# A change to a kernel

A Trainium2 kernel in Tile. Each change is traced through the code before it is run; then its result is given, and at the end why.

## The inputs

From the reference program:

~~~python
kernel_name = 'mk_flamingo_gated_d2_seqx_r4_57d6a2'
~~~

The reference program's inputs, by name, type and shape:

~~~text
x: float32 [8, 512, 512]
ctx_2048: float32 [8, 64, 512]
mask_BxS2_bk0: bool [8, 64]
g_xattn: float32 [2]
g_ffn: float32 [2]
L0_xattn_Wq: float32 [512, 512]
L0_xattn_Wg: float32 [512, 512]
L0_xattn_bg: float32 [512]
L0_xattn_Wkv: float32 [1024, 512]
L0_xattn_Wo: float32 [512, 512]
L0_ffn_proj1: float32 [2048, 512]
L0_ffn_proj1_bias: float32 [2048]
L0_ffn_proj2: float32 [512, 2048]
L0_ffn_proj2_bias: float32 [512]
L0_ffn_gate_w: float32 [512, 8]
L1_ffn_gate_weight: float32 [32, 512]
L1_ffn_gate_up_proj: float32 [32, 384, 512]
L1_ffn_down_proj: float32 [32, 512, 192]
L1_ffn_merge_groups: int32 [32]
L1_ffn_dominant_experts: int32 [8]
~~~

## The kernel

This version passes the check below.

~~~python
import math
from contextlib import ExitStack
import concourse.bass as bass
import concourse.tile as tile
from concourse import mybir
from concourse._compat import with_exitstack
from concourse.bass import ds, ts
from concourse.masks import make_identity
F32 = mybir.dt.float32
I32 = mybir.dt.int32
U8 = mybir.dt.uint8
BF16 = mybir.dt.bfloat16
AF = mybir.ActivationFunctionType
ALU = mybir.AluOpType
AX = mybir.AxisListType
PSUM = bass.MemoryType.PSUM
P = 128
B, S, D = 8, 512, 512
M = 64
NT = S // P
NC = D // P
HD = 32
DFF = 2048
NF = DFF // P
E, G, I = 32, 8, 192
NJ = G * I // P
LN_EPS = 1e-5
ATT_EPS = 1e-6
NEG = 1e30
H2 = 256
@with_exitstack
def flamingo_kernel(
    ctx: ExitStack,
    tc: tile.TileContext,
    x: bass.AP,
    ctx_in: bass.AP,
    mask: bass.AP,
    g_xattn: bass.AP,
    g_ffn: bass.AP,
    wq: bass.AP,
    wg: bass.AP,
    bg: bass.AP,
    wkv: bass.AP,
    wo: bass.AP,
    p1: bass.AP,
    b1: bass.AP,
    p2: bass.AP,
    b2: bass.AP,
    router: bass.AP,
    gu: bass.AP,
    dn: bass.AP,
    mg: bass.AP,
    de: bass.AP,
    out: bass.AP,
):
    nc = tc.nc
    stack = ctx.enter_context
    const = stack(tc.tile_pool(name="const", bufs=1))
    work = stack(tc.tile_pool(name="work", bufs=2))
    small = stack(tc.tile_pool(name="small", bufs=2))
    dram = stack(tc.tile_pool(name="dram", bufs=1, space=bass.MemoryType.DRAM))
    phase = ExitStack()
    awork = phase.enter_context(tc.tile_pool(name="attention", bufs=1))
    first = ExitStack()
    start = first.enter_context(tc.tile_pool(name="start", bufs=1))
    ps = phase.enter_context(tc.tile_pool(name="ps", bufs=4, space=PSUM))
    kvp = first.enter_context(tc.tile_pool(name="kvp", bufs=2, space=PSUM))
    bank = {"ps": ps}
    def psum(name):
        return bank["ps"].tile([P, 512], F32, tag="ps", name=name)
    def acc_bank(name):
        return bank["acc"].tile([P, 2, H2], F32, tag="acc", name=name)
    def temp(name):
        return work.tile([P, 512], F32, tag="t2", name=name, bufs=8)
    def halves(t):
        return t.rearrange("p (n t) -> p n t", t=H2)
    RING = 16
    def ring(name):
        return work.tile([P, 2, H2], F32, tag="ring", name=name, bufs=RING)
    xs = {}
    between = {
        (ph, b): dram.tile([P, NT, D], F32, tag=f"x_{ph}_{b}", name=f"x_{ph}_{b}")
        for ph in ("ff0", "ff1")
        for b in range(B)
    }
    def load_x(ph, b):
        t = work.tile([P, NT, D], F32, tag="x", name=f"x_{ph}{b}", bufs=3)
        if ph == "xa0":
            src = x[ts(b, S), :].rearrange("(t p) d -> p t d", p=P)
        else:
            src = between[ph, b]
        nc.sync.dma_start(out=t, in_=src)
        xs[ph, b] = t
    stores = []
    def flush():
        while stores:
            store_x(*stores.pop(0))
    def store_x(ph, b):
        t = xs.pop((ph, b))
        if ph == "ff1":
            for i in range(NT):
                nc.sync.dma_start(out=out[ds(b * S + i * P, P), :], in_=t[:, i, :])
        else:
            nc.sync.dma_start(out=between[{"xa0": "ff0", "ff0": "ff1"}[ph], b], in_=t)
    ctx_pairs = [start.tile([P, D], F32, tag=f"ctx{n}", name=f"ctx2_{n}") for n in range(B // 2)]
    w_kv = {}
    def load_ctx(pair):
        nc.sync.dma_start(out=ctx_pairs[pair], in_=ctx_in[ts(pair, P), :])
    def load_kv(what, at):
        for c in range(NC):
            t = ring(f"w_{what}{c}").rearrange("p n f -> p (n f)")
            nc.sync.dma_start(out=t, in_=wkv[ts(c, P), at : at + D])
            w_kv[what, c] = t
    load_ctx(0)
    load_kv("k", 0)
    load_x("xa0", 0)
    load_ctx(1)
    load_kv("v", D)
    load_ctx(2)
    load_ctx(3)
    ident = const.tile([P, P], F32, tag="ident", name="ident")
    make_identity(nc, ident)
    heads = awork.tile([P, HD], F32, tag="heads", name="heads")
    nc.vector.memset(heads, 0.0)
    for h in range(P // HD):
        nc.vector.memset(heads[ts(h, HD), ts(h, 8)], 1.0)
    neg_half = const.tile([P, NT], F32, tag="neg_half", name="neg_half")
    nc.vector.memset(neg_half, -0.5)
    bg_sb = const.tile([P, NC], F32, tag="bg", name="bg_sb")
    for c in range(NC):
        nc.gpsimd.dma_start(out=bg_sb[ts(c, HD), :], in_=bg.rearrange("(h e) c -> c e h", e=HD)[c])
    bg_half = const.tile([P, NC], F32, tag="bgh", name="bg_half")
    nc.vector.tensor_scalar(bg_half, bg_sb, 0.5, None, ALU.mult)
    gates_in = const.tile([P, 4], F32, tag="gates_in", name="gates_in")
    nc.gpsimd.dma_start(out=gates_in[:, 0:2], in_=g_xattn.partition_broadcast(P))
    nc.gpsimd.dma_start(out=gates_in[:, 2:4], in_=g_ffn.partition_broadcast(P))
    gates = const.tile([P, 4], F32, tag="gates", name="gates")
    nc.scalar.activation(gates, gates_in, AF.Tanh)
    gates_half = const.tile([P, 4], F32, tag="gates_half", name="gates_half")
    nc.vector.tensor_scalar(gates_half, gates, 0.5, None, ALU.mult)
    gate_xa0, gate_xa1, gate_ff0 = gates_half[:, 0:1], gates[:, 1:2], gates[:, 2:3]
    gate_ff1 = gates_half[:, 3:4]
    def combining(eng, w, gate):
        sub = ALU.subtract
        if gate is not None:
            for t in w[0:4]:
                eng.tensor_scalar(t, t, gate, None, ALU.mult)
                yield
        eng.tensor_tensor(w[5], w[3], w[1], sub)
        yield
        eng.tensor_tensor(w[1], w[1], w[0], sub)
        yield
        eng.tensor_tensor(w[4], w[3], w[1], sub)
        yield
        eng.tensor_tensor(w[6], w[2], w[4], sub)
        yield
    def combine(eng, w, gate):
        for _ in combining(eng, w, gate):
            pass
    def open_attention(name):
        t = awork.tile([P, 7, 2, H2], F32, tag=name, name=name)
        return [t[:, k] for k in range(7)]
    w_q, w_g, w_o = (open_attention(n) for n in ("w_q", "w_g", "w_o"))
    for half in range(2):
        for j in range(2):
            rows = wq.rearrange("(c p) f -> p c f", p=P)
            nc.sync.dma_start(out=w_q[2 * half + j], in_=rows[:, ts(half, 2), ts(j, H2)])
    raw_g = []
    for c in range(NC):
        raw_g.append(ring(f"raw_g{c}").rearrange("p n f -> p (n f)"))
        nc.sync.dma_start(out=raw_g[c], in_=wg[ts(c, P), :])
    rows = wo.rearrange("(c h e) f -> c h e f", c=NC, h=NC)
    for j in range(2):
        for h in range(NC):
            for c in range(NC):
                nc.sync.dma_start(
                    out=w_o[2 * (h // 2) + j][ts(c, HD), h % 2, :], in_=rows[c, h][:, ts(j, H2)]
                )
    load_x("xa0", 1)
    def order_gate():
        for c in range(NC):
            t = raw_g[c].rearrange("p (c h e) -> p h c e", c=NC, h=NC)
            for j in range(2):
                dst = w_g[2 * (c // 2) + j][:, c % 2, :].rearrange("p (h c e) -> p h c e", h=2, c=NC)
                nc.scalar.copy(dst, t[:, ts(j, 2)])
        combine(nc.gpsimd, w_g, None)
        combine(nc.gpsimd, w_o, gate_xa0)
    store = {
        (ph, kind, i, q): dram.tile([P, 2, H2], F32, tag=f"{ph}_{kind}{i}_{q}", name=f"{ph}_{kind}{i}_{q}")
        for ph, kind, n in (("ff0", "up", 4), ("ff0", "down", 4), ("ff1", "up", 6), ("ff1", "down", 3))
        for i in range(n)
        for q in range(7)
    }
    picked = []
    def pick_experts():
        for g in range(G):
            picked.append(nc.sync.value_load(de_sb[0:1, g : g + 1], min_val=0, max_val=E - 1))
    def pieces(lo, hi, cut):
        at = lo
        while at < hi:
            end = min(hi, (at // I + 1) * I, (at // cut + 1) * cut)
            yield at // I, at, end
            at = end
    def raw_p1(t, i):
        src = p1.rearrange("(c p) f -> p c f", p=P)
        for half in range(2):
            for j in range(2):
                nc.sync.dma_start(
                    out=t[2 * half + j],
                    in_=src[:, ts(half, 2), DFF // 2 * j + H2 * i : DFF // 2 * j + H2 * (i + 1)],
                )
    def raw_p2(t, i):
        src = p2.rearrange("(c p) f -> p c f", p=P)
        for half in range(2):
            for j in range(2):
                c = NF // 2 * half + 2 * i
                nc.sync.dma_start(out=t[2 * half + j], in_=src[:, c : c + 2, ts(j, H2)])
    def raw_gu(t, i):
        for g, lo, hi in pieces(H2 * i, H2 * (i + 1), H2):
            for j in range(2):
                at = j * I + lo - g * I
                for half in range(2):
                    nc.sync.dma_start(
                        out=t[2 * half + j][:, :, lo - H2 * i : hi - H2 * i],
                        in_=gu[ds(picked[g], 1), ts(half, H2), at : at + hi - lo].rearrange(
                            "o (c p) f -> p (o c) f", p=P
                        ),
                    )
    def raw_dn(t, i):
        for g, lo, hi in pieces(512 * i, 512 * (i + 1), P):
            c = lo // P - 4 * i
            for j in range(2):
                nc.sync.dma_start(
                    out=t[2 * (c // 2) + j][lo % P : (hi - 1) % P + 1, c % 2, :],
                    in_=dn[ds(picked[g], 1), lo - g * I : hi - g * I, ts(j, H2)].rearrange(
                        "o i h -> (o i) h"
                    ),
                )
    def build_weights(ph, tile7):
        todo = {
            "ff0": (("up", raw_p1, 4, None), ("down", raw_p2, 4, gate_ff0)),
            "ff1": (("up", raw_gu, 6, None), ("down", raw_dn, 3, gate_ff1)),
        }[ph]
        todo = [(kind, raw, i, gate) for kind, raw, n, gate in todo for i in range(n)]
        def load(kind, raw, i, gate):
            t = tile7(f"{ph}_{kind}{i}")
            raw(t, i)
            return t
        t = load(*todo[0])
        yield
        for n, (kind, raw, i, gate) in enumerate(todo):
            following = load(*todo[n + 1]) if n + 1 < len(todo) else None
            yield from combining(nc.gpsimd, t, gate)
            for q in range(7):
                nc.sync.dma_start(out=store[ph, kind, i, q], in_=t[q])
            yield
            t = following
    def normed(ph, b, tag):
        xb = xs[ph, b]
        xnT = work.tile([P, NC, S], F32, tag="xnT", name=f"xnT_{tag}")
        mv = small.tile([P, NT, 2], F32, tag="mv", name=f"mv_{tag}")
        for t in range(NT):
            st = small.tile([P, 6], F32, tag="st", name=f"st_{tag}_{t}")
            nc.vector.bn_stats(st, xb[:, t, :])
            nc.vector.bn_aggr(mv[:, t, :], st)
        var = small.tile([P, NT], F32, tag="var", name=f"var_{tag}")
        nc.vector.tensor_scalar(var, mv[:, :, 1], LN_EPS, None, ALU.add)
        rstd = small.tile([P, NT], F32, tag="rstd", name=f"rstd_{tag}")
        nc.gpsimd.tensor_tensor(rstd, var, neg_half, ALU.pow)
        if ph == "xa0":
            yield
        for t in range(NT):
            xn = work.tile([P, D], F32, tag="xn", name=f"xn_{tag}_{t}")
            nc.vector.tensor_scalar(
                xn, xb[:, t, :], mv[:, t, 0:1], rstd[:, t : t + 1], ALU.subtract, ALU.mult
            )
            pt = psum(f"pt_{tag}_{t}").rearrange("p (c q) -> p c q", q=P)
            for c in range(NC):
                nc.tensor.transpose(pt[:, c, :], xn[:, ts(c, P)], ident)
            nc.scalar.copy(xnT[:, :, ts(t, P)], pt)
            yield
        return xnT
    blocks = {}
    kv = {}
    def keys_values():
        ctxT, k, v = {}, {}, {}
        def transposed(pair):
            pt = psum(f"pctx_{pair}").rearrange("p (c q) -> p c q", q=P)
            for c in range(NC):
                nc.tensor.transpose(pt[:, c, :], ctx_pairs[pair][:, ts(c, P)], ident)
            ctxT[pair] = start.tile([P, NC, P], F32, tag="ctxT", name=f"ctxT_{pair}", bufs=2)
            nc.scalar.copy(ctxT[pair], pt)
        def projected(pair):
            pk, pv = psum(f"pk_{pair}"), psum(f"pv_{pair}")
            for p, what in ((pk, "k"), (pv, "v")):
                for c in range(NC):
                    nc.tensor.matmul(
                        p, lhsT=ctxT[pair][:, c, :], rhs=w_kv[what, c], start=c == 0, stop=c == NC - 1
                    )
            k[pair] = start.tile([P, D], F32, tag="k", name=f"k_{pair}", bufs=2)
            features(k[pair], pk, f"k_{pair}")
            v[pair] = start.tile([P, NC, P + HD], F32, tag="v", name=f"v_{pair}", bufs=2)
            nc.gpsimd.memset(v[pair][:, :, P : P + HD], 1.0)
            nc.scalar.copy(v[pair][:, :, 0:P], pv.rearrange("p (c q) -> p c q", q=P))
        def summed(pair):
            p = [kvp.tile([P, NC, H2], F32, tag="kv", name=f"pkv_{2 * pair + r}") for r in range(2)]
            for c in range(NC):
                for r in range(2):
                    rows = ts(r, M)
                    nc.tensor.matmul(
                        p[r][:, c, 0 : P + HD],
                        lhsT=k[pair][rows, ts(c, P)],
                        rhs=v[pair][rows, c, :],
                        start=True,
                        stop=True,
                    )
            for r in range(2):
                b = 2 * pair + r
                summary = awork.tile([P, NC, HD], F32, tag=f"summary{b}", name=f"summary_{b}")
                for h in range(NC):
                    nc.scalar.copy(summary[ts(h, HD)], p[r][ts(h, HD), :, ts(h, HD)])
                ksum = awork.tile([P, NC, HD], F32, tag=f"ksum{b}", name=f"ksum_{b}")
                nc.vector.tensor_tensor(
                    ksum, p[r][:, :, P : P + HD], heads.unsqueeze(1).to_broadcast([P, NC, HD]), ALU.mult
                )
                kv[b] = summary, ksum
        transposed(0)
        yield
        for pair in range(B // 2):
            if pair + 1 < B // 2:
                transposed(pair + 1)
            projected(pair)
            yield
            if pair:
                summed(pair - 1)
            yield
        summed(B // 2 - 1)
        yield
    def features(dst, src, tag):
        shape = [P, *src.shape[1:]]
        e = temp(f"fe_{tag}")
        if len(shape) == 3:
            e = halves(e)
        nc.scalar.activation(e, src, AF.Relu, scale=-1.0)
        nc.scalar.activation(e, e, AF.Exp, scale=-1.0)
        nc.vector.scalar_tensor_tensor(dst, src, 0.0, e, ALU.max, ALU.add)
    def prep_xa0(b):
        xnT = yield from normed("xa0", b, f"xa0_{b}")
        yield "last"
        blocks["xa0", b] = xnT, token_combinations("xa0", b, xnT)
    def token_combinations(ph, b, xnT):
        s = work.tile([P, 4, 2, H2], F32, tag="S", name=f"S_{ph}_{b}", bufs=1)
        a11, a12 = xnT[:, 0:2, 0:H2], xnT[:, 2:4, 0:H2]
        a21, a22 = xnT[:, 0:2, H2:S], xnT[:, 2:4, H2:S]
        nc.vector.tensor_tensor(s[:, 0], a21, a22, ALU.add)
        nc.vector.tensor_tensor(s[:, 1], s[:, 0], a11, ALU.subtract)
        nc.vector.tensor_tensor(s[:, 2], a11, a21, ALU.subtract)
        nc.vector.tensor_tensor(s[:, 3], a12, s[:, 1], ALU.subtract)
        return s
    def prep_ff0(b):
        yield
        xnT = yield from normed("ff0", b, f"ff0_{b}")
        xb = xs["ff0", b]
        for t in range(NT):
            nc.gpsimd.tensor_tensor(xb[:, t, :], xb[:, t, :], b2_sb, ALU.add)
        yield "last"
        blocks["ff0", b] = xnT, token_combinations("ff0", b, xnT)
    def cross_attention(b):
        xb = xs["ff1", b]
        c2 = hpool.tile([P, D], F32, tag="ctx", name=f"ctxd_{b}", bufs=2)
        for h in range(2):
            nc.gpsimd.dma_start(out=c2[ts(h, M), :], in_=ctx_in[ts(b, M), :])
        maskf = small.tile([P, M], F32, tag="maskf", name=f"maskf_{b}")
        nc.vector.tensor_copy(maskf, mask_sb[:, ts(b, M)])
        shift = small.tile([P, M], F32, tag="shift", name=f"shift_{b}")
        nc.vector.tensor_scalar(shift, maskf, 1.0, NEG, ALU.subtract, ALU.mult)
        gate = small.tile([P, 1], F32, tag="gate", name=f"gate_{b}")
        nc.vector.reduce_max(gate, maskf, AX.X)
        nc.vector.tensor_scalar(gate, gate, gate_xa1, None, ALU.mult)
        pt = psum(f"pctxd_{b}").rearrange("p (c q) -> p c q", q=P)
        for c in range(NC):
            nc.tensor.transpose(pt[:, c, 0:M], c2[0:M, ts(c, P)], ident[0:M, 0:M])
        ctxT = hpool.tile([P, NC, M], F32, tag="ctxdT", name=f"ctxdT_{b}", bufs=1)
        nc.scalar.copy(ctxT, pt[:, :, 0:M])
        xnT = yield from normed("ff1", b, f"xa1_{b}")
        psc = psum(f"psc_{b}")[:, 0 : NT * M].rearrange("p (t m) -> p t m", m=M)
        for t in range(NT):
            for c in range(NC):
                nc.tensor.matmul(
                    psc[:, t, :],
                    lhsT=xnT[:, c, ts(t, P)],
                    rhs=ctxT[:, c, :],
                    start=c == 0,
                    stop=c == NC - 1,
                )
        sc = hpool.tile([P, NT, M], F32, tag="sc", name=f"sc_{b}", bufs=1)
        nc.vector.scalar_tensor_tensor(
            sc, psc, 1.0 / math.sqrt(D), maskf.unsqueeze(1).to_broadcast([P, NT, M]), ALU.mult, ALU.mult
        )
        nc.vector.tensor_tensor(sc, sc, shift.unsqueeze(1).to_broadcast([P, NT, M]), ALU.add)
        top = small.tile([P, NT], F32, tag="top", name=f"top_{b}")
        nc.vector.tensor_reduce(top, sc, AX.X, ALU.max, negate=True)
        yield
        total = small.tile([P, NT], F32, tag="total", name=f"total_{b}")
        for t in range(NT):
            nc.scalar.activation(
                sc[:, t, :], sc[:, t, :], AF.Exp, bias=top[:, t : t + 1], accum_out=total[:, t : t + 1]
            )
        coef = small.tile([P, NT], F32, tag="coef", name=f"coef_{b}")
        nc.vector.reciprocal(coef, total)
        nc.vector.tensor_scalar(coef, coef, gate, None, ALU.mult)
        yield
        pe = psum(f"pe_{b}")[:, 0 : 2 * P].rearrange("p (u q) -> p u q", q=P)
        for u in range(NT // 2):
            nc.tensor.transpose(
                pe[:, u, :], sc[:, ts(u, 2), :].rearrange("p t m -> p (t m)"), ident
            )
        eT = hpool.tile([P, NT // 2, P], F32, tag="eT", name=f"eT_{b}", bufs=1)
        nc.scalar.copy(eT, pe)
        yield
        for t in range(NT):
            pr = psum(f"pr_{b}_{t}")
            half = ts(t % 2, M)
            nc.tensor.matmul(pr, lhsT=eT[half, t // 2, :], rhs=c2[half, :], start=True, stop=True)
            nc.vector.scalar_tensor_tensor(
                xb[:, t, :], pr, coef[:, t : t + 1], xb[:, t, :], ALU.mult, ALU.add
            )
            if t % 2:
                yield
    def prep_ff1(b):
        yield
        yield from cross_attention(b)
        xnT = yield from normed("ff1", b, f"ff1_{b}")
        pl = psum(f"pl_{b}")[:, 0 : NT * E].rearrange("p (t e) -> p t e", e=E)
        for t in range(NT):
            for c in range(NC):
                nc.tensor.matmul(
                    pl[:, t, :],
                    lhsT=xnT[:, c, ts(t, P)],
                    rhs=router_sb[:, c, :],
                    start=c == 0,
                    stop=c == NC - 1,
                )
        top = small.tile([P, NT], F32, tag="rtop", name=f"rtop_{b}")
        nc.vector.tensor_reduce(top, pl, AX.X, ALU.max, negate=True)
        pr = work.tile([P, NT, E], F32, tag="router", name=f"router_{b}", bufs=1)
        for t in range(NT):
            nc.scalar.activation(pr[:, t, :], pl[:, t, :], AF.Exp, bias=top[:, t : t + 1])
        yield
        best = small.tile([P, NT, 8], F32, tag="best", name=f"best_{b}")
        rest = work.tile([P, NT, E], F32, tag="rest", name=f"rest_{b}", bufs=1)
        for t in range(NT):
            nc.vector.max(best[:, t, :], pr[:, t, :])
            nc.vector.match_replace(rest[:, t, :], best[:, t, :], pr[:, t, :], 0.0)
        total = small.tile([P, NT], F32, tag="rtotal", name=f"rtotal_{b}")
        nc.vector.tensor_reduce(total, best, AX.X, ALU.add)
        nc.vector.reciprocal(total, total)
        nc.vector.tensor_tensor(pr, pr, rest, ALU.subtract)
        nc.vector.tensor_tensor(pr, pr, total.unsqueeze(2).to_broadcast([P, NT, E]), ALU.mult)
        yield
        parts = work.tile([P, NT, 3, E], BF16, tag="parts", name=f"parts_{b}", bufs=1)
        for k in range(3):
            nc.vector.tensor_copy(parts[:, :, k, :], pr)
            if k < 2:
                nc.vector.tensor_tensor(pr, pr, parts[:, :, k, :], ALU.subtract)
        pw = bank["ps"].tile([P, 1024], BF16, tag="ps", name=f"pw_{b}")
        for t in range(NT):
            nc.tensor.transpose(
                pw[0 : 3 * E, ts(t, P)], parts[:, t].rearrange("p k e -> p (k e)"), ident_bf
            )
        weights = work.tile([3 * E, S], BF16, tag="weights", name=f"weights_{b}", bufs=2)
        nc.scalar.copy(weights, pw[0 : 3 * E, 0:S])
        yield "last"
        blocks["ff1", b] = xnT, token_combinations("ff1", b, xnT), weights
    ident_bf = const.tile([P, P], BF16, tag="ident_bf", name="ident_bf")
    nc.vector.tensor_copy(ident_bf, ident)
    ORDER = (1, 2, 6, 5, 7, 4, 3)
    SLOT = {1: 0, 2: 2, 3: 3, 4: 6, 5: 1, 6: 4, 7: 5}
    BANK = {1: "x", 6: "x", 7: "x", 4: "x", 5: "w", 3: "w", 2: "z"}
    OPENS = (1, 5, 2)
    class Unit:
        banks: dict
        def step(self, m):
            name = BANK[m]
            if m in OPENS:
                self.banks[name] = acc_bank(f"{name}_{self.tag}")
            self.product(m, self.banks[name])
            self.after(m, self.banks[name])
        def weights(self, m):
            return ring_w.pop((self.ph, self.kind, self.b, self.i, m))
        def mark(self, m, k):
            return dict(start=m in OPENS and k == 0, stop=True, skip_group_check=True)
    class Up(Unit):
        kind = "up"
        def __init__(self, ph, b, i):
            self.ph, self.b, self.i, self.tag = ph, b, i, f"{ph}_{b}_{i}"
            self.banks, self.s = {}, {}
        def product(self, m, p):
            xnT, s = blocks[self.ph, self.b][0:2]
            (w,) = self.weights(m)
            for n in range(2):
                for c in range(2):
                    moving = {
                        1: xnT[:, c, 0:H2],
                        2: xnT[:, 2 + c, 0:H2],
                        4: xnT[:, 2 + c, H2:S],
                        5: s[:, 0, c, :],
                        6: s[:, 1, c, :],
                        7: s[:, 2, c, :],
                        3: s[:, 3, c, :],
                    }[m]
                    nc.tensor.matmul(
                        p[:, n, :],
                        lhsT=w[:, c, ts(n, P)],
                        rhs=moving,
                        **self.mark(m, 2 * n + c),
                    )
        def after(self, m, p):
            if m in (1, 6, 7):
                self.s[m] = halves(temp(f"u{m}_{self.tag}"))
                nc.scalar.copy(self.s[m], p)
            if m == 2:
                self.part(1, 1, p, self.s[1])
            if m == 7:
                self.part(2, 2, self.banks["w"], self.s[7])
            if m == 4:
                self.part(2, 1, p, None)
            if m == 3:
                self.part(1, 2, p, self.s[6])
    inner = {}
    def combine_inner(at, prefix=""):
        a11, a12, a21, a22, s1, s2 = (inner[prefix + k][:, at, :] for k in INNER)
        nc.vector.tensor_tensor(s1, a21, a22, ALU.add)
        nc.vector.tensor_tensor(s2, s1, a11, ALU.subtract)
        nc.vector.tensor_tensor(a21, a11, a21, ALU.subtract)
    INNER = ("a11", "a12", "a21", "a22", "s1", "s2")
    def open_inner(ph, b, n):
        for k in INNER:
            inner[k] = hpool.tile([P, n, H2], F32, tag=k, name=f"{k}_{ph}_{b}")
    class Ff0Up(Up):
        def part(self, r, c, p, s):
            if (r, c) == (1, 1) and self.i == 0:
                open_inner("ff0", self.b, NF // 2)
            h = inner[f"a{r}{c}"][:, ts(self.i, 2), :]
            if s is not None:
                nc.vector.tensor_tensor(h, p, s, ALU.add)
                p = h
            for n in range(2):
                f = NF // 2 * (c - 1) + 2 * self.i + n
                nc.scalar.activation(h[:, n, :], p[:, n, :], AF.Gelu, bias=b1_sb[:, f : f + 1])
            if (r, c) == (1, 2):
                combine_inner(ts(self.i, 2))
    class Ff1Up(Up):
        def part(self, r, c, p, s):
            if (r, c) == (1, 1):
                if self.i == 0:
                    open_inner("ff1", self.b, NJ // 2)
                self.g = {}
            if c == 1:
                g = halves(temp(f"g{r}_{self.tag}"))
                th = halves(temp(f"th{r}_{self.tag}"))
                if s is not None:
                    nc.vector.tensor_tensor(g, p, s, ALU.add)
                    p = g
                nc.scalar.activation(th, p, AF.Tanh, scale=0.5)
                pw = halves(psum(f"pw{r}_{self.tag}"))
                weights = blocks["ff1", self.b][2]
                for n in range(2):
                    nc.tensor.matmul(
                        pw[:, n, :],
                        lhsT=member[:, ts(2 * self.i + n, P)],
                        rhs=weights[:, ts(r - 1, H2)],
                        start=True,
                        stop=True,
                    )
                nc.vector.scalar_tensor_tensor(g, th, 1.0, p, ALU.add, ALU.mult)
                nc.vector.tensor_tensor(g, g, pw, ALU.mult)
                self.g[r] = g
                if r == 2:
                    h = inner["a2" + "12"[self.i % 2]][:, ts(self.i // 2, 2), :]
                    nc.vector.tensor_tensor(h, self.up22, g, ALU.mult)
            else:
                h = inner[f"a{r}" + "12"[self.i % 2]][:, ts(self.i // 2, 2), :]
                u = halves(temp(f"up{r}_{self.tag}"))
                nc.vector.tensor_tensor(u, p, s, ALU.add)
                if r == 2:
                    self.up22 = u
                else:
                    nc.vector.tensor_tensor(h, u, self.g[1], ALU.mult)
                    if self.i % 2:
                        combine_inner(ts(self.i // 2, 2))
    class Down(Unit):
        kind, i, prefix = "down", 0, ""
        def __init__(self, ph, b, chunks):
            self.ph, self.b, self.chunks, self.tag, self.banks = ph, b, chunks, f"{ph}_{b}_down", {}
        def product(self, m, p):
            names = {1: "a11", 2: "a12", 4: "a22", 5: "s1", 6: "s2", 7: "a21", 3: "s2"}
            if m == 1:
                self.inner = {k: inner[self.prefix + k] for k in INNER}
            a = self.inner[names[m]]
            w = self.weights(m)
            for k in range(self.chunks):
                for t in range(2):
                    nc.tensor.matmul(
                        p[:, t, :],
                        lhsT=a[:, k, ts(t, P)],
                        rhs=w[k // 2][:, k % 2, :],
                        **self.mark(m, 2 * k + t),
                    )
        def after(self, m, p):
            xb = xs[self.ph, self.b]
            parts = {1: (1, 1), 2: (1, 1), 6: (1, 2), 7: (2, 2), 4: (2, 1), 3: (1, 2)}
            todo = [(parts[m], p)] if m in parts else []
            if m == 7:
                todo.append(((2, 2), self.banks["w"]))
            for (r, c), src in todo:
                dst = xb[:, ts(r - 1, 2), ts(c - 1, H2)]
                nc.vector.tensor_tensor(dst, src, dst, ALU.add)
            if m == 6:
                s2, a12 = self.inner["s2"], self.inner["a12"]
                nc.vector.tensor_tensor(s2, a12, s2, ALU.subtract)
            if m == 3:
                stores.append((self.ph, self.b))
    class QUp(Up):
        ph, i = "xa0", 0
        def __init__(self, b):
            super().__init__("xa0", b, 0)
            self.tag = f"q{b}"
            self.q = aunits.tile([P, NC, S], F32, tag="q", name=f"q_{b}", bufs=2)
        def weights(self, m):
            return (w_q[SLOT[m]],)
        def part(self, r, c, p, s):
            if s is not None:
                t = halves(temp(f"qs{r}{c}_{self.tag}"))
                nc.vector.tensor_tensor(t, p, s, ALU.add)
                p = t
            features(self.q[:, ts(c - 1, 2), ts(r - 1, H2)], p, f"{r}{c}_{self.tag}")
    class GUp(Up):
        def __init__(self, b):
            super().__init__("xa0", b, 1)
            self.tag = f"g{b}"
            self.th = aunits.tile([P, NC, S], F32, tag="th", name=f"th_{b}")
        def weights(self, m):
            return (w_g[SLOT[m]],)
        def part(self, r, c, p, s):
            dst = self.th[:, ts(c - 1, 2), ts(r - 1, H2)]
            if s is not None:
                nc.vector.tensor_tensor(dst, p, s, ALU.add)
                p = dst
            for n in range(2):
                f = 2 * (c - 1) + n
                nc.scalar.activation(dst[:, n, :], p[:, n, :], AF.Tanh, bias=bg_half[:, f : f + 1], scale=0.5)
    def denominators(b, q, parts):
        pd = psum(f"pd_{b}")
        for c in range(NC):
            nc.tensor.matmul(pd[ts(c, HD), :], lhsT=kv[b][1][:, c, :], rhs=q[:, c, :], start=True, stop=True)
        z = temp(f"z_{b}")
        nc.vector.tensor_scalar(z, pd, ATT_EPS, None, ALU.add)
        yield
        for r in range(2):
            nc.vector.reciprocal(z[:, ts(r, H2)], z[:, ts(r, H2)])
            yield
        for k in range(2):
            nc.scalar.copy(parts, z)
            yield
            nc.vector.scalar_tensor_tensor(
                parts if k else z, parts, beyond[:, k : k + 1], z, ALU.mult, ALU.add
            )
        yield
    def attend(b, q, th, parts):
        summary = kv[b][0]
        for h in range(NC):
            pz = psum(f"pz{h}_{b}")
            nc.tensor.matmul(pz, lhsT=spread[:, h, :], rhs=parts, start=True, stop=True)
            nc.vector.scalar_tensor_tensor(th[:, h, :], th[:, h, :], 1.0, pz, ALU.add, ALU.mult)
        pn = [psum(f"pn{h}_{b}") for h in range(NC)]
        for c in range(NC):
            for h in range(NC):
                rows = ts(h, HD)
                nc.tensor.matmul(
                    pn[h][ts(c, HD), :], lhsT=summary[rows, c, :], rhs=q[rows, c, :], start=True, stop=True
                )
        a = aunits.tile([P, 2, 2, 2, H2], F32, tag="a", name=f"a_{b}")
        for h in range(NC):
            nc.vector.tensor_tensor(
                a[:, :, h // 2, h % 2, :], halves(th[:, h, :]), halves(pn[h]), ALU.mult
            )
        for k in ("s1", "s2"):
            inner["x" + k] = aunits.tile([P, 2, H2], F32, tag=k, name=f"{k}_xa0_{b}")
        for r in range(2):
            for c in range(2):
                inner[f"xa{r + 1}{c + 1}"] = a[:, r, c]
        combine_inner(slice(0, 2), "x")
    class ODown(Down):
        def __init__(self, b):
            super().__init__("xa0", b, 2)
            self.prefix = "x"
        def weights(self, m):
            return (w_o[SLOT[m]],)
    late = []
    def steps(units):
        for u in units:
            for m in ORDER[:5]:
                yield u, m
                if m == 1:
                    yield from late
                    late.clear()
            late.extend((u, k) for k in ORDER[5:])
    work_list = (
        [("xa0", b, prep_xa0(b)) for b in range(B)]
        + [("ff0", b, prep_ff0(b)) for b in range(B)]
        + [("ff1", b, prep_ff1(b)) for b in range(B)]
    )
    ready = set()
    def some(prep):
        if prep not in ready and next(prep, None) == "last":
            ready.add(prep)
    keys = keys_values()
    prep = work_list[0][2]
    next(keys)
    next(prep)
    for n, _ in enumerate(keys):
        if n == 0:
            combine(nc.vector, w_q, None)
        if n == 1:
            order_gate()
        if n >= 1:
            some(prep)
    spread = awork.tile([P, NC, P], BF16, tag="spread", name="spread")
    spread_f = start.tile([P, NC, NC, HD], F32, tag="spread_f", name="spread_f")
    nc.gpsimd.memset(spread_f, 1.0)
    for sign, base in ((1, 0), (-1, 2)):
        nc.gpsimd.affine_select(
            out=spread_f,
            in_=spread_f,
            compare_op=ALU.is_ge,
            fill=0.0,
            base=base,
            pattern=[[-8 * sign, NC], [-HD * sign, NC], [0, HD]],
            channel_multiplier=sign,
        )
    nc.gpsimd.tensor_copy(spread, spread_f.rearrange("p h c e -> p h (c e)"))
    beyond_j = start.tile([P, 2, P // 8], F32, tag="beyond_j", name="beyond_j")
    nc.gpsimd.memset(beyond_j, -1.0)
    for sign, base in ((1, -1), (-1, 7)):
        nc.gpsimd.affine_select(
            out=beyond_j,
            in_=beyond_j,
            compare_op=ALU.is_ge,
            fill=0.0,
            base=base,
            pattern=[[-1 if sign > 0 else 0, 2], [-8 * sign, P // 8]],
            channel_multiplier=sign,
        )
    beyond = const.tile([P, 2], F32, tag="beyond", name="beyond")
    nc.vector.tensor_reduce(beyond, beyond_j, AX.X, ALU.add)
    b1_sb = const.tile([P, NF], F32, tag="b1", name="b1_sb")
    nc.gpsimd.dma_start(out=b1_sb, in_=b1)
    b2_sb = const.tile([P, D], F32, tag="b2", name="b2_sb")
    nc.gpsimd.dma_start(out=b2_sb, in_=b2.partition_broadcast(P))
    nc.vector.tensor_scalar(b2_sb, b2_sb, gate_ff0, None, ALU.mult)
    mask_sb = const.tile([P, B * M], U8, tag="mask", name="mask_sb")
    nc.gpsimd.dma_start(out=mask_sb, in_=mask.partition_broadcast(P))
    router_sb = const.tile([P, NC, E], F32, tag="router", name="router_sb")
    nc.gpsimd.dma_start(out=router_sb, in_=router.rearrange("(c p) e -> p c e", p=P))
    de_sb = const.tile([1, G], I32, tag="de", name="de_sb")
    nc.sync.dma_start(out=de_sb, in_=de)
    mg_i = const.tile([3 * E, 1], I32, tag="mg_i", name="mg_i")
    for k in range(3):
        nc.gpsimd.dma_start(out=mg_i[ts(k, E), :], in_=mg)
    mg_f = const.tile([3 * E, 1], F32, tag="mg_f", name="mg_f")
    nc.vector.tensor_copy(mg_f, mg_i)
    member = const.tile([3 * E, G * I], BF16, tag="member", name="member")
    numbers = start.tile([3 * E, G * I], F32, tag="numbers", name="numbers", bufs=1)
    nc.gpsimd.iota(
        numbers.rearrange("e (g i) -> e g i", i=I),
        pattern=[[1, G], [0, I]],
        base=0,
        channel_multiplier=0,
        allow_small_or_imprecise_dtypes=True,
    )
    nc.vector.tensor_scalar(member, numbers, mg_f, None, ALU.is_equal)
    first.close()
    bank["acc"] = phase.enter_context(tc.tile_pool(name="acc", bufs=4, space=PSUM, reuse_waits="tile"))
    aunits = phase.enter_context(tc.tile_pool(name="attention_units", bufs=1, reuse_waits="tile"))
    for _ in prep:
        pass
    builder = build_weights("ff0", lambda name: [ring(f"raw_{name}_{q}") for q in range(7)])
    done = None
    for b in range(B):
        prep = work_list[b + 1][2]
        q = QUp(b)
        for n, (u, m) in enumerate(steps([q])):
            u.step(m)
            if n == 4:
                flush()
            if n % 2:
                next(builder, None)
        if 1 <= b and b + 1 < B:
            load_x("xa0", b + 1)
        if b == B - 1:
            load_x("ff0", 0)
        if done is not None:
            attend(*done)
        g = GUp(b)
        for n, (u, m) in enumerate(steps([g])):
            u.step(m)
            if n % 2:
                next(builder, None)
            if n in (3, 5):
                some(prep)
        parts = aunits.tile([P, S], BF16, tag="zparts", name=f"zparts_{b}")
        den = denominators(b, q.q, parts)
        if not done:
            for _ in den:
                pass
        for n, (u, m) in enumerate(steps([ODown(done[0])] if done else [])):
            u.step(m)
            next(den, None)
            if n in (0, 2, 4):
                some(prep)
            if n % 2:
                next(builder, None)
        for _ in den:
            pass
        for _ in prep:
            pass
        done = b, q.q, g.th, parts
    for _ in builder:
        pass
    attend(*done)
    for u, m in [*steps([ODown(B - 1)]), *late]:
        u.step(m)
    late.clear()
    flush()
    phase.close()
    bank.update(
        ps=stack(tc.tile_pool(name="ff_ps", bufs=3, space=PSUM, reuse_waits="tile")),
        acc=stack(tc.tile_pool(name="ff_acc", bufs=5, space=PSUM, reuse_waits="tile")),
    )
    hpool = stack(tc.tile_pool(name="inner", bufs=1, reuse_waits="tile"))
    build = ExitStack()
    buildp = build.enter_context(tc.tile_pool(name="build", bufs=2, reuse_waits="tile"))
    def build_tiles(name):
        t = buildp.tile([P, 7, 2, H2], F32, tag="build", name=f"build_{name}")
        return [t[:, q] for q in range(7)]
    pick_experts()
    builder = build_weights("ff1", build_tiles)
    def units_of(ph, b):
        if ph == "ff0":
            return [Ff0Up(ph, b, i) for i in range(4)] + [Down(ph, b, NF // 2)]
        return [Ff1Up(ph, b, i) for i in range(6)] + [Down(ph, b, NJ // 2)]
    plan = []
    for n in range(B, 3 * B):
        plan += [(u, m, n) for u, m in steps(units_of(*work_list[n][0:2]))]
    plan += [(u, m, 3 * B - 1) for u, m in late]
    ring_w = {}
    def load_steps():
        for u, m, _ in plan:
            key = (u.ph, u.kind, u.b, u.i, m)
            ring_w[key] = []
            for i in [u.i] if u.kind == "up" else range(u.chunks // 2):
                t = ring(f"w_{u.ph}_{u.kind}_{u.b}_{i}_{m}")
                nc.sync.dma_start(out=t, in_=store[u.ph, u.kind, i, SLOT[m]])
                ring_w[key].append(t)
                yield
    loads = load_steps()
    for _ in range(RING):
        next(loads)
    at, held = None, False
    for u, m, n in plan:
        if n != at:
            if at is not None and n < 3 * B:
                for _ in work_list[n][2]:
                    pass
            at, k, held = n, 0, False
        u.step(m)
        for _ in range(1 if u.kind == "up" else u.chunks // 2):
            next(loads, None)
        k += 1
        if k == 6:
            flush()
        if k % 4 == 0:
            next(builder, None)
        if n + 1 == 3 * B:
            continue
        ph2, b2_, prep = work_list[n + 1]
        if k == 4:
            load_x(ph2, b2_)
        if held:
            if u.kind == "down" and u.b == work_list[n][1] and m == 2:
                for _ in prep:
                    pass
            continue
        every = 6 if ph2 == "ff0" else 2 if u.ph == "ff1" else 1
        if k > 5 and k % every == 0 and next(prep, None) == "last":
            held = True
    flush()
    build.close()
def kernel(**inputs):
    import numpy as np
    import concourse.bacc as bacc
    from concourse.bass_utils import run_bass_kernel_spmd
    a = {k: np.asarray(v) for k, v in inputs.items()}
    laid_out = {
        "x": a["x"].reshape(B * S, D),
        "ctx": a["ctx_2048"].reshape(B * M, D),
        "mask": a["mask_BxS2_bk0"].reshape(1, B * M),
        "g_xattn": a["g_xattn"].reshape(1, 2),
        "g_ffn": a["g_ffn"].reshape(1, 2),
        "wq": a["L0_xattn_Wq"].T,
        "wg": a["L0_xattn_Wg"].T,
        "bg": a["L0_xattn_bg"].reshape(NC, P).T,
        "wkv": a["L0_xattn_Wkv"].T,
        "wo": a["L0_xattn_Wo"].T,
        "p1": a["L0_ffn_proj1"].T,
        "b1": a["L0_ffn_proj1_bias"].reshape(NF, P).T,
        "p2": a["L0_ffn_proj2"].T,
        "b2": a["L0_ffn_proj2_bias"].reshape(1, D),
        "router": a["L1_ffn_gate_weight"].T,
        "gu": a["L1_ffn_gate_up_proj"].transpose(0, 2, 1),
        "dn": a["L1_ffn_down_proj"].transpose(0, 2, 1),
        "mg": a["L1_ffn_merge_groups"].reshape(E, 1),
        "de": a["L1_ffn_dominant_experts"].reshape(1, G),
    }
    nc = bacc.Bacc("TRN2", target_bir_lowering=False, num_devices=1)
    arrays, args = {}, []
    for name, v in laid_out.items():
        v = np.ascontiguousarray(v)
        arrays[f"in_{name}"] = v
        args.append(
            nc.dram_tensor(f"in_{name}", v.shape, U8 if v.dtype == bool else mybir.dt.from_np(v.dtype), kind="ExternalInput").ap()
        )
    args.append(nc.dram_tensor("out", (B * S, D), F32, kind="ExternalOutput").ap())
    with tile.TileContext(nc) as tc:
        flamingo_kernel(tc, *args)
    r = run_bass_kernel_spmd(nc, [arrays], core_ids=[0])
    return np.asarray(r.results[0]["out"]).reshape(B, S, D)
~~~

## The check

Each version is built for the chip and then run in the instruction-level simulator with its race detector on. The run must end, and the outputs must be finite and agree with the reference within bounds. A version can fail by a data race, a semaphore race, a deadlock, NaN or inf, wrong values, a read of memory that it has not written, or a refusal by the build. The simulator fills memory that was never written with NaN and refuses most reads of bytes that still belong to an earlier tile. Tile gives a tile its slot at its first write; tiles of one tag take their slots in the order in which the code first writes them, while other ready work may be reordered; a deadlock over slots is found when the kernel is built.

## Change 1, to the kernel above

~~~diff
--- before.py
+++ after.py
@@ -383,16 +383,23 @@
         ctxT = hpool.tile([P, NC, M], F32, tag="ctxdT", name=f"ctxdT_{b}", bufs=1)
         nc.scalar.copy(ctxT, pt[:, :, 0:M])
         xnT = yield from normed("ff1", b, f"xa1_{b}")
-        psc = psum(f"psc_{b}")[:, 0 : NT * M].rearrange("p (t m) -> p t m", m=M)
-        for t in range(NT):
-            for c in range(NC):
+        pst = psum(f"pst_{b}")[:, 0:H2]
+        for c in range(NC):
+            for r in range(2):
                 nc.tensor.matmul(
-                    psc[:, t, :],
-                    lhsT=xnT[:, c, ts(t, P)],
-                    rhs=ctxT[:, c, :],
+                    pst[ts(r, M), :],
+                    lhsT=ctxT[:, c, :],
+                    rhs=xnT[:, c, :].rearrange("p (u r q) -> p r u q", u=2, r=2)[:, r],
                     start=c == 0,
                     stop=c == NC - 1,
                 )
+        scT = hpool.tile([P, H2], F32, tag="scT", name=f"scT_{b}", bufs=1)
+        nc.scalar.copy(scT, pst)
+        yield
+        psc = psum(f"psc_{b}")[:, 0:H2]
+        for u in range(2):
+            nc.tensor.transpose(psc[:, ts(u, P)], scT[:, ts(u, P)], ident)
+        psc = psc.rearrange("p (t m) -> p t m", m=M)
         sc = hpool.tile([P, NT, M], F32, tag="sc", name=f"sc_{b}", bufs=1)
         nc.vector.scalar_tensor_tensor(
             sc, psc, 1.0 / math.sqrt(D), maskf.unsqueeze(1).to_broadcast([P, NT, M]), ALU.mult, ALU.mult
@@ -431,16 +438,22 @@
         yield
         yield from cross_attention(b)
         xnT = yield from normed("ff1", b, f"ff1_{b}")
-        pl = psum(f"pl_{b}")[:, 0 : NT * E].rearrange("p (t e) -> p t e", e=E)
-        for t in range(NT):
-            for c in range(NC):
+        plt = psum(f"plt_{b}")[:, 0:P]
+        for c in range(NC):
+            for t in range(NT):
                 nc.tensor.matmul(
-                    pl[:, t, :],
-                    lhsT=xnT[:, c, ts(t, P)],
-                    rhs=router_sb[:, c, :],
+                    plt[ts(t, E), :],
+                    lhsT=router_sb[:, c, :],
+                    rhs=xnT[:, c, ts(t, P)],
                     start=c == 0,
                     stop=c == NC - 1,
                 )
+        lT = work.tile([P, P], F32, tag="lT", name=f"lT_{b}", bufs=1)
+        nc.scalar.copy(lT, plt)
+        yield
+        pl = psum(f"pl_{b}")[:, 0 : NT * E]
+        nc.tensor.transpose(pl, lT, ident)
+        pl = pl.rearrange("p (t e) -> p t e", e=E)
         top = small.tile([P, NT], F32, tag="rtop", name=f"rtop_{b}")
         nc.vector.tensor_reduce(top, pl, AX.X, ALU.max, negate=True)
         pr = work.tile([P, NT, E], F32, tag="router", name=f"router_{b}", bufs=1)
@@ -458,22 +471,24 @@
         nc.vector.tensor_tensor(pr, pr, rest, ALU.subtract)
         nc.vector.tensor_tensor(pr, pr, total.unsqueeze(2).to_broadcast([P, NT, E]), ALU.mult)
         yield
-        parts = work.tile([P, NT, 3, E], BF16, tag="parts", name=f"parts_{b}", bufs=1)
-        for k in range(3):
-            nc.vector.tensor_copy(parts[:, :, k, :], pr)
-            if k < 2:
-                nc.vector.tensor_tensor(pr, pr, parts[:, :, k, :], ALU.subtract)
-        pw = bank["ps"].tile([P, 1024], BF16, tag="ps", name=f"pw_{b}")
+        pt = psum(f"pwt_{b}")[:, 0:P]
+        nc.tensor.transpose(pt, pr.rearrange("p t e -> p (t e)"), ident)
+        wT = work.tile([P, P], F32, tag="lT", name=f"wT_{b}", bufs=1)
+        nc.scalar.copy(wT, pt)
+        yield
+        pg = psum(f"pg_{b}")
         for t in range(NT):
-            nc.tensor.transpose(
-                pw[0 : 3 * E, ts(t, P)], parts[:, t].rearrange("p k e -> p (k e)"), ident_bf
-            )
-        weights = work.tile([3 * E, S], BF16, tag="weights", name=f"weights_{b}", bufs=2)
-        nc.scalar.copy(weights, pw[0 : 3 * E, 0:S])
+            rows = ts(t, E)
+            nc.tensor.matmul(pg[:, ts(t, P)], lhsT=to_group[rows, :], rhs=wT[rows, :], start=True, stop=True)
+        weights = work.tile([P, S], BF16, tag="weights", name=f"weights_{b}", bufs=2)
+        rest = temp(f"wrest_{b}")
+        nc.scalar.copy(weights, pg)
+        nc.vector.scalar_tensor_tensor(rest, weights, beyond_part[:, 0:1], pg, ALU.mult, ALU.add)
+        yield
+        nc.scalar.copy(weights, rest)
+        nc.vector.scalar_tensor_tensor(weights, weights, beyond_part[:, 1:2], rest, ALU.mult, ALU.add)
         yield "last"
         blocks["ff1", b] = xnT, token_combinations("ff1", b, xnT), weights
-    ident_bf = const.tile([P, P], BF16, tag="ident_bf", name="ident_bf")
-    nc.vector.tensor_copy(ident_bf, ident)
     ORDER = (1, 2, 6, 5, 7, 4, 3)
     SLOT = {1: 0, 2: 2, 3: 3, 4: 6, 5: 1, 6: 4, 7: 5}
     BANK = {1: "x", 6: "x", 7: "x", 4: "x", 5: "w", 3: "w", 2: "z"}
@@ -566,10 +581,11 @@
                 pw = halves(psum(f"pw{r}_{self.tag}"))
                 weights = blocks["ff1", self.b][2]
                 for n in range(2):
+                    rows = ts(2 * r - 2 + n, E)
                     nc.tensor.matmul(
                         pw[:, n, :],
-                        lhsT=member[:, ts(2 * self.i + n, P)],
-                        rhs=weights[:, ts(r - 1, H2)],
+                        lhsT=member[rows, ts(2 * self.i + n, P)],
+                        rhs=weights[rows, ts(r - 1, H2)],
                         start=True,
                         stop=True,
                     )
@@ -740,20 +756,28 @@
             channel_multiplier=sign,
         )
     nc.gpsimd.tensor_copy(spread, spread_f.rearrange("p h c e -> p h (c e)"))
-    beyond_j = start.tile([P, 2, P // 8], F32, tag="beyond_j", name="beyond_j")
-    nc.gpsimd.memset(beyond_j, -1.0)
-    for sign, base in ((1, -1), (-1, 7)):
-        nc.gpsimd.affine_select(
-            out=beyond_j,
-            in_=beyond_j,
-            compare_op=ALU.is_ge,
-            fill=0.0,
-            base=base,
-            pattern=[[-1 if sign > 0 else 0, 2], [-8 * sign, P // 8]],
-            channel_multiplier=sign,
+    def modulo(n):
+        t = start.tile([P, P // n], F32, tag=f"mod_{n}", name=f"mod_{n}_terms")
+        nc.gpsimd.iota(
+            t, pattern=[[-n, P // n]], base=0, channel_multiplier=1, allow_small_or_imprecise_dtypes=True
         )
+        for sign, base in ((1, 0), (-1, n - 1)):
+            nc.gpsimd.affine_select(
+                out=t,
+                in_=t,
+                compare_op=ALU.is_ge,
+                fill=0.0,
+                base=base,
+                pattern=[[-n * sign, P // n]],
+                channel_multiplier=sign,
+            )
+        r = const.tile([P, 1], F32, tag=f"mod{n}", name=f"mod{n}")
+        nc.vector.tensor_reduce(r, t, AX.X, ALU.add)
+        return r
+    mod8, mod32 = modulo(8), modulo(32)
     beyond = const.tile([P, 2], F32, tag="beyond", name="beyond")
-    nc.vector.tensor_reduce(beyond, beyond_j, AX.X, ALU.add)
+    for k in range(2):
+        nc.vector.tensor_scalar(beyond[:, k : k + 1], mod8, float(k), -1.0, ALU.is_gt, ALU.mult)
     b1_sb = const.tile([P, NF], F32, tag="b1", name="b1_sb")
     nc.gpsimd.dma_start(out=b1_sb, in_=b1)
     b2_sb = const.tile([P, D], F32, tag="b2", name="b2_sb")
@@ -765,13 +789,27 @@
     nc.gpsimd.dma_start(out=router_sb, in_=router.rearrange("(c p) e -> p c e", p=P))
     de_sb = const.tile([1, G], I32, tag="de", name="de_sb")
     nc.sync.dma_start(out=de_sb, in_=de)
-    mg_i = const.tile([3 * E, 1], I32, tag="mg_i", name="mg_i")
-    for k in range(3):
+    mg_i = const.tile([P, 1], I32, tag="mg_i", name="mg_i")
+    for k in range(NT):
         nc.gpsimd.dma_start(out=mg_i[ts(k, E), :], in_=mg)
-    mg_f = const.tile([3 * E, 1], F32, tag="mg_f", name="mg_f")
+    mg_f = const.tile([P, 1], F32, tag="mg_f", name="mg_f")
     nc.vector.tensor_copy(mg_f, mg_i)
-    member = const.tile([3 * E, G * I], BF16, tag="member", name="member")
-    numbers = start.tile([3 * E, G * I], F32, tag="numbers", name="numbers", bufs=1)
+    to_group = const.tile([P, P], F32, tag="to_group", name="to_group")
+    nc.gpsimd.iota(
+        to_group.rearrange("p (k g) -> p k g", g=G),
+        pattern=[[0, P // G], [1, G]],
+        base=0,
+        channel_multiplier=0,
+        allow_small_or_imprecise_dtypes=True,
+    )
+    nc.vector.tensor_scalar(to_group, to_group, mg_f, None, ALU.is_equal)
+    beyond_part = const.tile([P, 2], F32, tag="beyond_part", name="beyond_part")
+    for k in range(2):
+        nc.vector.tensor_scalar(beyond_part[:, k : k + 1], mod32, 8.0 * k + 7.0, -1.0, ALU.is_gt, ALU.mult)
+    used = start.tile([P, 1], F32, tag="used", name="used")
+    nc.vector.tensor_scalar(used, mod32, 24.0, None, ALU.is_lt)
+    member = const.tile([P, G * I], BF16, tag="member", name="member")
+    numbers = start.tile([P, G * I], F32, tag="numbers", name="numbers", bufs=1)
     nc.gpsimd.iota(
         numbers.rearrange("e (g i) -> e g i", i=I),
         pattern=[[1, G], [0, I]],
@@ -779,7 +817,7 @@
         channel_multiplier=0,
         allow_small_or_imprecise_dtypes=True,
     )
-    nc.vector.tensor_scalar(member, numbers, mg_f, None, ALU.is_equal)
+    nc.vector.tensor_scalar(member, numbers, mod8, used, ALU.is_equal, ALU.mult)
     first.close()
     bank["acc"] = phase.enter_context(tc.tile_pool(name="acc", bufs=4, space=PSUM, reuse_waits="tile"))
     aunits = phase.enter_context(tc.tile_pool(name="attention_units", bufs=1, reuse_waits="tile"))
~~~

### Trace

1. Hunks in order.
- Scores: `ctxT` becomes the stationary operand; PSUM `pst` [128, 256], SBUF `scT`, two transposes into `psc`, one new `yield`.
- Router logits: PSUM `plt` [128, 128], SBUF `lT` (tag "lT", bufs=1), one transpose into `pl`.
- Routing weights: PSUM `pt`, SBUF `wT` (tag "lT"), four matmuls into PSUM `pg`, `weights` [128, 512] bf16, a second `rest` from `temp`; `ident_bf` removed.
- `Ff1Up.part`: `member` and `weights` sliced by `rows = ts(2 * r - 2 + n, E)`, output `pw[:, n, :]`.
- `modulo`, `mod8`, `mod32` replace `beyond_j`.
- `mg_i` on 128 partitions, `to_group`, `beyond_part`, `used`, `member` [128, 1536].

2. Score accumulation. `pst[ts(r, M), :]` with `start=c == 0` issues (c=0, r=0), (c=0, r=1), then c=1..3. Two groups are open in one bank. Does the second start clear the bits of the first? The Trainium skill, page "PSUM — Partial Sum Buffer", says the cleared region is the bank times the quadrants the matmul writes. r=0 writes partitions 0-63 and r=1 writes 64-127, so the quadrants are disjoint and both sums survive. Both matmuls contract over partitions 0-127, so they are column tiles of one row tile, which may share a bank.

3. Score layout. `"p (u r q) -> p r u q"` gives token = 256u + 128r + q, so tile t = 2u + r. `pst[64r + m, 128u + q]` is the score of token q of tile t against context row m. After the transpose of block u, `psc[q, 128u + 64r + m]` = `psc[q, 64t + m]`. For u=0, r=1 the column is 64 + m (t=1); for u=1, r=1 it is 192 + m (t=3). This matches `"p (t m) -> p t m"`. `nc.scalar.copy(scT, pst)` reads 128 partitions by 256 columns, all written.

4. Router logits. `plt[ts(t, E), :]` covers partitions 32t to 32t+31, one quadrant for each t, with starts 0, 32, 64, 96. Each start at c=0 clears only its own quadrant. K is 128 from partition 0 for all sixteen matmuls. `lT[32t + e, q]` transposes to `pl[q, 32t + e]`, the layout `(t e)` that `tensor_reduce(top, pl, ...)` expects.

5. Tag "lT" with one slot. `lT` is last read by `nc.tensor.transpose(pl, lT, ident)`. `wT` is first written later by `nc.scalar.copy(wT, pt)`, whose input depends on `pl`. The slot is therefore free when `wT` needs it. `wT` is last read by the `pg` matmuls, before `lT` of batch b+1 is written.

6. Constants. `modulo(8)`: iota gives p − 8j; the selects keep p − 8j ≥ 0 and 7 − p + 8j ≥ 0. For p=0, j=0 gives 0; for p=77, j=9 gives 5; for p=127, j=15 gives 7. `beyond[:, k]` is −1 where mod8 > k. The old code gave −1 where k+1 ≤ p − 8j ≤ 7, the same set. `beyond_part` is −1 where mod32 > 7 and where mod32 > 15; `used` is 1 where mod32 < 24. Both pointer scalars in `tensor_scalar(member, numbers, mod8, used, ...)` are fp32 and start at partition 0. `used` lives in `start` and is read before `first.close()`.

7. Values of the split. `to_group[32k + e, j]` = (j mod 8 == mg[e]), so `pg[j, token]` is the summed weight of group j mod 8. With hi = bf16(pg): rows 0-7 of a quadrant keep `rest` = pg and end as hi. Rows 8-15 get `rest` = pg − hi and end as its bf16 value. Rows 16-23 end as the remainder after that. Rows 24-31 are finite and meet zeros in `member`. The sum over 32 rows restores the group weight, so the arithmetic holds.

8. The `pg` matmuls. `pg = psum(f"pg_{b}")` is [128, 512] fp32, 2 KiB a partition, exactly one bank. The loop:
`nc.tensor.matmul(pg[:, ts(t, P)], lhsT=to_group[rows, :], rhs=wT[rows, :], start=True, stop=True)` with `rows = ts(t, E)`.
- t=0: operand partitions 0-31, output bytes 0-511.
- t=1: operand partitions 32-63, output bytes 512-1023.
- t=3: operand partitions 96-127, output bytes 1536-2047.

Every output spans 128 partitions, so all four quadrants of the bank. The operand start partition selects the row tile, so these are four row tiles, and matmuls on different row tiles run at the same time in the array. May they write one bank? The Trainium skill, page "PSUM — Partial Sum Buffer", says different row tiles may not access one bank at once, that software has to synchronise them, and that disjoint columns do not help; such a pair raised the collision error when measured. Tile gives two TensorE instructions queue order only, which does not cover writes from different row tiles. All four wait on the same `wT` copy and become ready together. No instruction of another engine and no wait stands between them in the printed loop. The four writes to one bank are unordered: a PSUM bank conflict, first at `prep_ff1(0)`.

9. The original kernel as a contrast. Its row-tiled matmuls keep banks apart. `summed` uses `p[r]`, one tile for each `rows = ts(r, M)`. `attend` uses `pn = [psum(...) for h in range(NC)]`, one bank for each row tile h. `cross_attention` opens `pr = psum(f"pr_{b}_{t}")` for every t. The removed transposes into `pw` read 128 partitions from partition 0, a single row tile. The new loop is the first to put several row tiles into one tile.

10. `Ff1Up.part`. `pw = halves(psum(...))` is one bank, with n=0 in columns 0-255 and n=1 in columns 256-511, all 128 partitions. For r=1 the rows are 0-31 and 32-63; for r=2 they are 64-95 and 96-127. Before the change both matmuls used `member[:, ...]` from partition 0, one row tile. Now each call issues two adjacent matmuls from different row tiles into one bank. This is the same conflict, twelve calls a batch, met after step 8 because it reads `weights`. The values would be right, since every quadrant of `weights` and `member` holds the same content.

11. Slots across the new yields. Before each new `yield` the PSUM tile has had its last reader written: `pst` by the `scT` copy, `plt` by the `lT` copy, `pt` by the `wT` copy, `pg` by the first `scalar_tensor_tensor`. So none of the three "ps" slots is held over. The "t2" tile `rest` is held over one `yield`, one or two unit steps, out of 8 slots, and its last reader is written at the next resume. A cycle over slots is not apparent, though a full schedule cannot be formed on paper.

12. Space. `member`, `numbers` and `weights` keep their bytes a partition. The larger additions are `scT` 1024 B, `lT` 512 B and `to_group` 512 B; `parts` (768 B) and `ident_bf` (256 B) are removed. The growth is about 1 KiB.

13. Weighing. Layouts, accumulation flags and the three-part split close correctly. The first fault is step 8: four row tiles write the single bank of `pg` with queue order alone, on every batch and independent of the data. Step 10 repeats it later. A refusal at build time for this pattern is possible, but the printed lines show no such check. The forecast is a data race reported as a PSUM bank conflict at the `pg` matmuls of batch 0.

Verdict before the run: it fails with a data race (chance of passing: 12 in 100).

### Result

The version failed with a data race.

~~~text
PsumBankConflict: PSUM bank conflict (core 0): PE WRITE(pg_0_7238) and the earlier PE WRITE(pg_0_7238) both use PSUM bank 1, partitions 0-31, and nothing orders them: the earlier instruction is PE instruction #2964 and engine PE is only synchronized with PE instructions through #2959. PSUM collision: two Tensor Engine matmuls from different row tiles (stationary operands at SBUF partitions 0 and 32, tiling mode 32x128) write the same PSUM bank quadrant (partitions 0-127 and 0-127) without ordering. The PE array runs different row tiles of one tiling mode concurrently; on trn2 this is NRT error 1004 (PSUM_COLLISION) at 4 or more fp32 columns per matmul and silently wrong sums at 1-2 columns.
Prior Instruction I-7239 :  PE Matmult wait:S[Activation_49]>=676 out=[dt.float32@pg_0_7238_set:[[512, 128], [1, 128]]] in=[dt.float32@wT_0_7226_set:[[128, 32], [1, 128]], dt.float32@to_group_624_set:[[128, 32], [1, 128]]] start_tensor_calc=True stop_tensor_calc=True tile_size=(32, 128) tile_position=(0, 0) 
Current Instruction I-7240 :  PE Matmult out=[dt.float32@pg_0_7238_set+128:[[512, 128], [1, 128]]] in=[dt.float32@wT_0_7226_set+4096:[[128, 32], [1, 128]], dt.float32@to_group_624_set+4096:[[128, 32], [1, 128]]] start_tensor_calc=True stop_tensor_calc=True tile_size=(32, 128) tile_position=(32, 0) 
~~~

## Trying a fix

Step 8 found it: I-7239 and I-7240 write `pg_0` from row tiles 0 and 32, bank 1, with PE synchronised only through #2959, before #2964. Here the patch gives each row tile of `pg` its own PSUM tile. Step 10's `pw` pair needs one row tile, since its quadrants hold equal content.

~~~diff
--- before.py
+++ after.py
@@ -477,12 +477,14 @@
         nc.scalar.copy(wT, pt)
         yield
-        pg = psum(f"pg_{b}")
-        for t in range(NT):
-            rows = ts(t, E)
-            nc.tensor.matmul(pg[:, ts(t, P)], lhsT=to_group[rows, :], rhs=wT[rows, :], start=True, stop=True)
         weights = work.tile([P, S], BF16, tag="weights", name=f"weights_{b}", bufs=2)
         rest = temp(f"wrest_{b}")
-        nc.scalar.copy(weights, pg)
-        nc.vector.scalar_tensor_tensor(rest, weights, beyond_part[:, 0:1], pg, ALU.mult, ALU.add)
+        for t in range(NT):
+            rows, cols = ts(t, E), ts(t, P)
+            pg = psum(f"pg_{b}_{t}")[:, 0:P]
+            nc.tensor.matmul(pg, lhsT=to_group[rows, :], rhs=wT[rows, :], start=True, stop=True)
+            nc.scalar.copy(weights[:, cols], pg)
+            nc.vector.scalar_tensor_tensor(
+                rest[:, cols], weights[:, cols], beyond_part[:, 0:1], pg, ALU.mult, ALU.add
+            )
         yield
         nc.scalar.copy(weights, rest)
@@ -582,5 +584,5 @@
                 weights = blocks["ff1", self.b][2]
                 for n in range(2):
-                    rows = ts(2 * r - 2 + n, E)
+                    rows = ts(2 * r - 2, E)
                     nc.tensor.matmul(
                         pw[:, n, :],
~~~

Four "ps" tiles put the row tiles in separate banks. The pool has three slots, so `pg_b_3` reuses one only after its copy and vector read, which orders the writers. No `yield` stands between these lines, so no `pg` tile is held. Each `pw` now has one row tile. The residual risk is a slot cycle in the shifted schedule or a fault later than batch 0; the split's arithmetic is unchanged, so passing is likely. Chance of passing: 83 in 100.

The patched version passed the check.

The pass bears out separate `pg` tiles and shows no slot deadlock; the patched version was not run on a chip. The forecast's "separate banks" is false for one tile: four tiles share three slots, so they cannot all have different banks, and `pg_b_3` waits for the readers of the tile whose slot it takes. The patch cures the fault and keeps the 32-row matmuls. The `pw` edit is not proven alone. The `pw` pair did not strictly need one row tile: equal content in the quadrants makes one row tile enough, and a PSUM tile for each row tile would also meet the rule.

## Why change 1 failed

The deciding rule is in the Trainium skill, page "PSUM — Partial Sum Buffer": row tiles of one tiling mode run concurrently, so two of them may not write one bank quadrant unordered. The error is measured at 4 or more fp32 columns; these matmuls write 128, so the collision error applies to them on a trn2 chip too. Before the change, the original's row-tiled matmuls had one PSUM tile per row tile (`p[r]`, `pn[h]`).

The trace in hindsight. Step 8 decided it, and the message names its first pair, t=0 and t=1.

The first run settles the doubt in step 13: the build did not refuse the pattern, and the race detector caught it. It also bears out step 11 for that version, since no deadlock over slots was found at build time; the patched version built as well.

The patched version leaves the score and logit matmuls of steps 2 to 4 and the three-part split of step 7 in place, and its outputs passed. The conflict of step 10 was never reported by a run, because the simulator stopped earlier and the patched version no longer has that pair.

To carry over. When a change slices `lhsT` and `rhs` by partition so that neighbouring matmuls start at different partitions, check that matmuls of different row tiles of one tiling mode write different PSUM tiles or quadrants, or that a wait or an explicit drain orders their writes; separate columns of one bank do not keep row tiles apart.
